# A change to a kernel

A Trainium2 kernel in raw Bass. Each change is traced through the code before it is run; then its result is given, and at the end why.

## The inputs

From the reference program:

~~~python
kernel_name = 'mk_flamingo_gated_d2_seqx_r4_65e72b'
~~~

The reference program's inputs, by name, type and shape:

~~~text
x: float32 [16, 256, 256]
ctx_1024: float32 [16, 256, 256]
g_xattn: float32 [2]
g_ffn: float32 [2]
L0_ffn_w_gate: float32 [704, 256]
L0_ffn_w_up: float32 [704, 256]
L0_ffn_w_down: float32 [256, 704]
L1_ffn_w_fc: float32 [1024, 256]
L1_ffn_b_fc: float32 [1024]
L1_ffn_w_proj: float32 [256, 1024]
L1_ffn_b_proj: float32 [256]
~~~

## The kernel

This version passes the check below. Parts that the changes do not touch are left out, as marked.

~~~python
from contextlib import ExitStack
import numpy as np
import concourse.bass as bass
from concourse import mybir
F32 = mybir.dt.float32
F32R = mybir.dt.float32r
BF16 = mybir.dt.bfloat16
I32 = mybir.dt.int32
U16 = mybir.dt.uint16
ALU = mybir.AluOpType
ACT = mybir.ActivationFunctionType
X = mybir.AxisListType.X
P = 128
B, T, D = 16, 256, 256
C = T // P
KD = D // P
I0 = 704
HALF = I0 // 2
I1 = 1024
# ... lines 20 to 22 left out
KH1 = I1 // P
NH = 16
HD = D // NH
# ... lines 26 to 37 left out
        self.j, self.par = j, par
        self.i = j * 2 + par
    def shifted(self, n):
        q, par = divmod(self.par + n, 2)
        other = Batch(self.j + q if q else self.j, par)
        if isinstance(other.i, int) and not 0 <= other.i < B:
            return None
        return other
    def count(self, each, k):
        return self.j * (2 * each) + (self.par * each + k)
def upto(steps, b, name):
    return b.count(len(steps), steps.index(name) + 1)
# ... lines 50 to 60 left out
def build(nc, x, ctx_1024, g_xattn, g_ffn, w_gate_up, w_down, w_fc, b_fc, w_proj, b_proj,
# ... lines 62 to 64 left out
    out_v = out.rearrange("(b c p) d -> b p c d", c=C, p=P)
    with ExitStack() as keep:
        def sb(name, shape, dt, scope=keep, side="left"):
            return scope.enter_context(nc.sbuf_tensor(name, shape, dt, side=side))
        xres = sb("xres", [P, B * C, D], F32)
        ctx = sb("ctx", [P, B * C, D], F32)
        gates = sb("gates", [P, 4], F32)
# ... lines 72 to 74 left out
        w_proj_t = sb("w_proj_t", [P, KH1, D], BF16)
        bias3 = sb("bias3", [P, I1 + D], BF16)
        ones3 = sb("ones3", [P, P], BF16)
# ... lines 78 to 80 left out
        def tiles(t, b):
            return t[:, bass.ds(b.i * C, C), :]
# ... lines 83 to 103 left out
V_HID1 = ["amax", "pow2", "magic"]
# ... lines 105 to 117 left out
def build_main(nc, load, loaded, out_v, g_xattn, g_ffn, w_gate_up, w_down, w_fc, b_fc, w_proj, b_proj, ident, decay,
               rope_cos, rope_sin, alibi, xres, ctx, gates, idf, idb, neg_half, f_eps,
               w1h, w1l, w2t, dec, w_fc_t, w_proj_t, bias3, ones3, tiles, free_layer0_weights):
    with ExitStack() as keep:
# ... lines 122 to 128 left out
        def sem(name):
            return keep.enter_context(nc.semaphore(name))
# ... lines 131 to 206 left out
        w3_raw = low("w3_raw", [P, I1 // P * D], F32)
        rope_set.close()
        left.close()
        F_NB, F_NBH = C * D // QB1, C * I1 // QB1
        w4_raw = low("w4_raw", [P, C * I1], F32)
        w3_codes = low("w3_codes", [P, I1 // P * D], BF16)
        w4_codes = low("w4_codes", [P, C * I1], BF16)
        left.close()
        f_hup = low("f_hup", [P, C * I1], F32)
        f_ht = low("f_ht", [P, 2, C, KH1, P], BF16)
        f_h = low("f_h", [P, 2, C * I1], F32)
        f_hcode = low("f_hcode", [P, 2, C, I1], BF16)
# ... lines 219 to 227 left out
        f_y = high("f_y", [P, 2, C, D], F32)
        f_hmag = high("f_hmag", [P, 2, F_NBH], F32)
# ... lines 230 to 249 left out
        f_ps_fc = [psum(f"f_ps_fc{c}", [P, 2, 512]) for c in range(C)]
# ... lines 251 to 271 left out
        f_hmax = f_small[:, 128:128 + F_NBH]
        v_xln, v_mix, v_yln, v_out = sem("v_xln"), sem("v_mix"), sem("v_yln"), sem("x2_ready")
        g_const, g_ln_step, g_ln = sem("g_ln_constants"), sem("g_ln_step"), sem("g_ln")
        v_yscale, v_yround, v_low = sem("v_yscale"), sem("v_yround"), sem("v_yt_low")
        v_mul, v_hscale, v_hround = sem("v_mul"), sem("v_hscale"), sem("v_hround")
        g_xsum, g_ys, g_yq, g_hs, g_hq = (sem(f"g_{n}") for n in ("xsum", "ys", "yq", "hs", "hq"))
        a_sq, a_xn, a_yn, a_yt = sem("a_sq"), sem("a_xnorm"), sem("a_ynorm"), sem("a_yt_high")
        a_ymag, a_hmag = sem("a_ymag"), sem("a_hmag")
        a_ht_first = sem("a_first_hidden_part")
        a_silu, a_ht = sem("a_silu"), sem("a_ht")
        t_r, t_yt, t_gu, t_ht, t_o = sem("t_r"), sem("t_yt"), sem("t_gu"), sem("t_ht"), sem("t_o")
        alone = sem("waits_alone")
        gates_loaded, const_loaded, bias_loaded = sem("gates_loaded"), sem("const_loaded"), sem("bias_loaded")
        gates_ready, idb_ready, g_laid = sem("gates_ready"), sem("idb_ready"), sem("g_constants_laid")
        bias_part, bias_rest, bias_placed = sem("bias_part"), sem("bias_rest"), sem("bias_placed")
        w_loaded = [sem(f"{name}_loaded") for name, _ in W_PARTS]
        v_w = [sem(f"{name}_steps") for name, _ in W_PARTS]
        a_wmag = [sem(f"{name}_magnitude") for name, _ in W_PARTS]
        t_w1, a_w1, v_w1low, t_w2, a_w2 = (sem(n) for n in ("t_w1", "w1_high_ready", "w1_low_ready", "t_w2", "w2_ready"))
        w34_loaded = [sem(f"w{n}_loaded") for n in (3, 4)]
        v_w34, g_w34_up, g_w34, t_w34, a_w34 = (sem(n) for n in ("v_w34", "w34_up", "w34_codes_ready", "t_w34", "w3_ready"))
        v_w4 = sem("w4_ready")
        w1_turns = [(kc, n0) for kc in range(KD) for n0 in (0, 4)] + [(kc, 8) for kc in range(KD)]
        def w1_span(k):
            kc, n0 = w1_turns[k]
            return kc, slice(n0 * P, min(n0 + 4, 2 * I0 // P) * P)
# ... lines 298 to 304 left out
        last = Batch(B // 2 - 1, 1)
        a_tables, a_bias_split = sem("tables_loaded"), sem("bias_split")
        a_laid = [sem("even_stack_laid_out"), sem("odd_stack_laid_out")]
        a_v_aug_laid = sem("v_aug_laid_out")
        a_v_qk, a_g_qk, a_v_max, a_v_out = sem("v_qk"), sem("g_qk"), sem("v_max"), sem("a_v_out")
        a_t_t, a_t_m, a_t_s, a_t_pv, a_t_out, a_t_mt = (sem(f"a_{n}") for n in ("t_t", "t_m", "t_s", "t_pv", "t_out", "t_mt"))
        a_v, a_t, a_exp, a_pv, a_mt = (sem(f"a_{n}") for n in ("a_v", "a_t", "a_exp", "a_pv", "a_mt"))
        a_max_row = [sem("even_max_rows"), sem("odd_max_rows")]
        a_alone = sem("a_waits_alone")
        f_v_ln, f_g_rstd, f_v_shift, f_a_norm = sem("f_v_ln"), sem("f_rstd_ready"), sem("f_shift_ready"), sem("f_normed")
        f_v_in, f_g_up, f_v_code = sem("f_v_in"), sem("f_xup_ready"), sem("f_xcode_ready")
# ... lines 316 to 321 stand in the diff
        f_a_stats, f_g_var = sem("f_a_stats"), sem("f_g_var")
        def f_blocks(t):
            return t.rearrange("p (q e) -> p q e", e=QB1)
        def f_spread(t, n):
            return t.unsqueeze(2).to_broadcast([P, n, QB1])
        last = Batch(B // 2 - 1, 1)
        lead = [Batch(n // 2, n % 2) for n in range(FFN_AHEAD)]
        def v_qk_steps(b):
            return V_QK if b.shifted(-1) else V_QK_FIRST
# ... lines 331 to 336 left out
        def _(sp):
            w1_v = w_gate_up.rearrange("(n p) d -> p n d", p=P)
            sp.dma_start(w_raw[WA][:, :].rearrange("p (n d) -> p n d", d=D), w1_v[:, 0:8, :]).then_inc(w_loaded[WA], 16)
            load(sp, first)
            sp.dma_start(w_raw[WB][:, :].rearrange("p (n d) -> p n d", d=D), w1_v[:, 8:, :]).then_inc(w_loaded[WB], 16)
            load(sp, second)
            sp.dma_start(w_raw[W2][:, :].rearrange("p (n d) -> p n d", d=I0),
                         w_down.rearrange("(n p) d -> p n d", p=P)).then_inc(w_loaded[W2], 16)
            sp.dma_start(a_cos[:, :], rope_cos).then_inc(a_tables, 16)
            sp.dma_start(a_sin[:, :], rope_sin).then_inc(a_tables, 16)
            sp.dma_start(a_bias[:, :], alibi).then_inc(a_tables, 16)
            def l0_load_next(b):
                if b.shifted(-2):
                    sp.wait_ge(loaded[b.par], b.j * 32)
                    load(sp, b)
            def at_place_max(b):
                sp.wait_ge(a_mt, b.count(1, 1))
                for half in range(2):
                    row = half * SLOT + R_MAX
                    sp.dma_start(a_stack_t[b.par][row:row + 1, 0, :, :].bitcast(F32),
                                 a_neg_max_t[half:NH:2, b.par, :].bitcast(F32)).then_inc(a_max_row[b.par], 16)
                if not b.shifted(-1):
                    sp.dma_start(w3_raw[:, :].rearrange("p (n d) -> p n d", d=D),
                                 w_fc.rearrange("(n p) d -> p n d", p=P)).then_inc(w34_loaded[0], 16)
                if b.shifted(1) and not b.shifted(2):
                    sp.dma_start(w4_raw[:, :].rearrange("p (n d) -> p n d", d=I1),
                                 w_proj.rearrange("(n p) d -> p n d", p=P)).then_inc(w34_loaded[1], 16)
            def ff_store(b):
# ... lines 365 to 370 stand in the diff
            over_batches(sp, l0_load_next)
            sp.wait_ge(bias_part, 3)
            sp.wait_ge(g_laid, 4)
            for part in range(3):
# ... lines 375 to 380 stand in the diff
        def _(pe):
            def turn_w1(k):
                kc, n0 = w1_turns[k]
                part = WA if n0 < 8 else WB
                pe.wait_ge(v_w[part], len(V_W))
                if k >= 4:
                    pe.wait_ge(v_w1low, k - 3)
                for m, n in enumerate(range(n0, min(n0 + 4, 2 * I0 // P))):
                    at = (n - (0 if n0 < 8 else 8)) * D + kc * P
                    ins = nc.tensor.transpose(ps_gu[:, k % 4, m * P:(m + 1) * P], w_raw[part][:, at:at + P], idf[:, :])
                ins.then_inc(t_w1, 1)
            def turn_w2(k):
# ... lines 393 to 396 left out
                bank = (ps_ta, ps_tb)[k % 2]
                for m in range(4):
# ... lines 399 to 401 left out
                    ins = nc.tensor.transpose(bank[0:rows, m * P:(m + 1) * P], w_raw[W2][:, at:at + rows], idf[:, :])
                ins.then_inc(t_w2, 1)
            def turn_w34(k):
# ... lines 405 to 408 left out
                bank = a_ps_m[:, at].rearrange("p a t -> p (a t)").bitcast(BF16)
                for m in range(8):
                    if n == 0:
                        ins = nc.tensor.transpose(bank[:, m * P:(m + 1) * P],
                                                  w3_codes[:, m * D + at * P:m * D + (at + 1) * P], idb[:, :])
                    else:
                        col = (m % 2) * I1 + (4 * at + m // 2) * P
                        ins = nc.tensor.transpose(bank[:, m * P:(m + 1) * P], w4_codes[:, col:col + P], idb[:, :])
                ins.then_inc(t_w34, 1)
# ... lines 418 to 427 left out
            def l0_turn_input(b):
# ... lines 429 to 431 left out
                elif not b.shifted(-2):
                    pe.wait_ge(v_low, b.shifted(-1).count(1, 1))
                elif b.shifted(1):
                    pe.wait_ge(v_mix, b.shifted(1).count(1, 1))
                bank = flat(ps_r[:, :, :])
                for kc in range(KD):
                    for c in range(C):
                        ins = nc.tensor.transpose(bank[:, (kc * C + c) * P:(kc * C + c + 1) * P],
                                                  yq[:, c, kc * P:(kc + 1) * P], idf[:, :])
                ins.then_inc(t_yt, 1)
            def l0_gate_up(b):
# ... lines 443 to 446 left out
                for u in range(4):
                    c, half, slot = u // 2, u % 2, u % 2
# ... lines 449 to 453 left out
                    elif b.shifted(-1):
                        pe.wait_ge(v_mul, b.shifted(-1).count(4, u + 3))
                    for which in range(2):
                        at = which * I0 + half * HALF
                        cols = slice(at, at + HALF)
                        into = ps_gu[:, 2 * slot + which, 0:HALF]
                        for kc in range(KD):
                            nc.tensor.matmul(into, yth[:, kc, c, :], w1h[:, kc, cols], start=kc == 0, stop=False)
                            nc.tensor.matmul(into, yth[:, kc, c, :], w1l[:, kc, cols], start=False, stop=False)
                            ins = nc.tensor.matmul(into, ytl[:, kc, c, :], w1h[:, kc, cols], start=False, stop=kc == KD - 1)
                    ins.then_inc(t_gu, 1)
            def l0_turn_hidden(b, g):
# ... lines 466 to 472 left out
                elif b.shifted(-1):
                    pe.wait_ge(a_ht, b.shifted(-1).count(4, g + 3))
                bank = (ps_ta, ps_tb)[g % 2]
                for n in range(KH0 // 2):
                    k = first_k + n
                    rows = P if k < KH0 - 1 else LAST0
                    ins = nc.tensor.transpose(bank[0:rows, n * P:(n + 1) * P],
                                              hq[:, c * I0 + k * P:c * I0 + k * P + rows], idf[:, :])
                ins.then_inc(t_ht, 1)
            def l0_down(b, g):
# ... lines 483 to 489 left out
                for n in range(KH0 // 2):
# ... lines 491 to 494 left out
                    ins = nc.tensor.matmul(ps_o[:, c, :], hqt[0:rows, g, n, :], w2t[0:rows, k, :],
                                           start=k == 0, stop=k == KH0 - 1)
                ins.then_inc(t_o, 1)
# ... lines 498 to 518 left out
            def at_turn(b, g):
                if g == 0:
                    pe.wait_ge(a_g_qk, upto(g_qk_steps(b), b, "q_lo"))
                if g >= 2:
                    pe.wait_ge(a_t, b.count(TG, g - 1))
                elif b.shifted(-1) and g == 0:
                    pe.wait_ge(a_v_max, b.shifted(-1).count(MU, M_LAST_IN_T + 1))
                elif b.shifted(-2):
                    pe.wait_ge(a_exp, b.shifted(-2).count(SU, U_LAST_IN_T + 1))
                which = g % 2
                for n in range(2):
                    pair = 2 * (g // 2) + n
                    for c in range(C):
                        ins = nc.tensor.transpose(
                            a_ps_t[:, g % 2, (n * C + c) * P:(n * C + c + 1) * P],
                            a_stack[:, b.par, which, c, 2 * pair:2 * pair + 2, :].rearrange("p h s -> p (h s)"), idf[:, :])
                ins.then_inc(a_t_t, 1)
            def at_scores_for_max(b, m):
                quad, c, half = m // 4, m // 2 % 2, m % 2
                rows = slice(half * SLOT, (half + 1) * SLOT)
# ... lines 539 to 541 left out
                elif m == 1:
                    pe.wait_ge(a_t, b.count(TG, TG - 1))
                elif m == 2 and b.shifted(-1):
                    pe.wait_ge(a_mt, b.shifted(-1).count(1, 1))
                elif b.shifted(-1):
                    pe.wait_ge(a_v_max, b.shifted(-1).count(MU, MU))
                for n in range(2):
                    pair = 2 * quad + n
                    ins = nc.tensor.matmul(max_bank(m)[:, n, :], a_stack_t[b.par][rows, 0, pair, c * P:(c + 1) * P],
                                           a_stack_t[b.par][rows, 1, pair, :], start=True, stop=True)
                ins.then_inc(a_t_m, 1)
            def at_turn_max(b):
                pe.wait_ge(a_v_max, b.count(MU, MU))
                for c in range(C):
                    ins = nc.tensor.transpose(a_ps_m[0:NH, 0, 0, c * P:(c + 1) * P], a_maxima[:, b.par, c, :], idf[:, :])
                ins.then_inc(a_t_mt, 1)
            def at_scores(b, u):
                quad, kc, half = u // 4, u // 2 % 2, u % 2
                rows = slice(half * SLOT, (half + 1) * SLOT)
# ... lines 561 to 564 left out
                elif u >= 2:
                    pe.wait_ge(a_exp, b.count(SU, last_in_score_bank(b, u) + 1))
                elif u < 2 and b.shifted(-1):
                    pe.wait_ge(a_exp, b.shifted(-1).count(SU, SU + u - 1))
                for n in range(2):
                    pair = 2 * quad + n
                    ins = nc.tensor.matmul(score_bank(b, u)[:, n, :], a_stack_t[b.par][rows, 1, pair, kc * P:(kc + 1) * P],
                                           a_stack_t[b.par][rows, 0, pair, :], start=True, stop=True)
                ins.then_inc(a_t_s, 1)
            def at_times_v(b, g):
# ... lines 575 to 578 left out
                if kc == 0:
                    if quad >= 2:
                        pe.wait_ge(a_pv, b.count(4, quad - 1))
                    elif b.shifted(-1):
                        pe.wait_ge(a_v_out, upto(V_OUT, b.shifted(-1), f"share{quad}"))
                for n in range(4):
                    ins = nc.tensor.matmul(a_ps_pv[32 * n:32 * n + 32, quad % 2, 0:T], a_v_aug[:, b.par, kc, 4 * quad + n, :],
                                           a_probs[:, (2 * g + n % 2) % 8, n // 2, :], start=kc == 0, stop=kc == 1)
                ins.then_inc(a_t_pv, 1)
            def at_turn_out(b):
                pe.wait_ge(a_pv, b.count(4, 4))
                for c in range(C):
                    for quad in range(4):
                        ins = nc.tensor.transpose(a_ps_pv[:, c, quad * P:(quad + 1) * P], a_pv_t[:, quad, c * P:(c + 1) * P],
                                                  idf[:, :])
                    ins.then_inc(a_t_out, 1)
            def at_body(b):
                nxt = b.shifted(1)
                if not nxt:
                    at_turn_max(b)
                    pe.wait_ge(a_mt, B)
# ... lines 600 to 627 left out
                if not nxt:
                    pe.wait_ge(v_w4, 2)
                    pe.wait_ge(bias_placed, 48)
                    ff_fc(lead[0], 0)
                    ff_fc(lead[0], 1)
                at_times_v(b, PG - 1)
            def ff_turn_input(b):
# ... lines 635 to 637 left out
                if b.shifted(-3):
                    pe.wait_ge(f_a_h, b.shifted(-3).count(C, 1))
                bank = f_ps_x.bitcast(BF16)
                for kc in range(KD):
                    for c in range(C):
                        ins = nc.tensor.transpose(bank[:, (kc * C + c) * P:(kc * C + c + 1) * P],
                                                  f_xcode[:, b.par, c, kc * P:(kc + 1) * P], idb[:, :])
                ins.then_inc(f_t_x, 1)
            def ff_fc(b, u):
                c, half = u // 2, u % 2
                cols = slice(half * 512, (half + 1) * 512)
                if u == 0:
                    pe.wait_ge(f_a_x, b.count(1, 1))
                if b.shifted(-1):
                    pe.wait_ge(f_a_gelu, b.shifted(-1).count(4, u + 1))
                elif u >= 2:
                    pe.wait_ge(a_exp, SU * B)
                nc.tensor.matmul(f_ps_fc[u // 2][:, u % 2, :], ones3[:, :], bias3[:, cols], start=True, stop=False)
                for kc in range(KD):
                    ins = nc.tensor.matmul(f_ps_fc[u // 2][:, u % 2, :], f_xt[:, b.par, kc, c, :], w_fc_t[:, kc, cols],
                                           start=False, stop=kc == KD - 1)
                ins.then_inc(f_t_fc, 1)
            def ff_turn_hidden(b, c):
                pe.wait_ge(f_v_hcode, b.count(C, c + 1))
                if c == 0 and b.shifted(2):
                    pe.wait_ge(f_a_x, b.shifted(2).count(1, 1))
                if c == 1 and not b.shifted(-1):
                    pe.wait_ge(a_v_out, len(V_OUT) * B)
                if b.shifted(-1):
                    pe.wait_ge(f_a_h, b.shifted(-1).count(C, c + 1))
                for k in range(KH1):
# ... lines 669 to 674 stand in the diff
                if c == 0 and not b.shifted(-1):
                    pe.wait_ge(a_v_out, len(V_OUT) * B)
                nc.tensor.matmul(f_ps_o[:, c, :], ones3[:, :], bias3[:, I1:I1 + D], start=True, stop=False)
                pe.wait_ge(f_a_h, b.count(C, c + 1))
                for k in range(KH1):
                    ins = nc.tensor.matmul(f_ps_o[:, c, :], f_ht[:, b.par, c, k, :], w_proj_t[:, k, :],
                                           start=False, stop=k == KH1 - 1)
                ins.then_inc(f_t_o, 1)
            def ff_body(b):
                prv, fwd = b.shifted(-1), b.shifted(2)
# ... lines 685 to 697 stand in the diff
                    ff_turn_input(b.shifted(3))
                ff_turn_hidden(b, 1)
            pe.wait_ge(const_loaded, 32)
            l0_decayed_sum(first)
            l0_decayed_sum(second)
            for k in range(4):
                turn_w1(k)
            l0_decayed_sum(third)
            l0_turn_input(first)
# ... lines 707 to 709 left out
            pe.wait_ge(v_mul, last.count(4, 4))
            for g in range(TG):
                at_turn(first, g)
            l0_turn_hidden(last, 0)
            l0_turn_hidden(last, 1)
            at_scores_for_max(first, 0)
            at_scores_for_max(first, 1)
            l0_down(last, 0)
            l0_turn_hidden(last, 2)
            at_scores_for_max(first, 2)
            at_scores_for_max(first, 3)
            l0_down(last, 1)
            l0_turn_hidden(last, 3)
            at_scores_for_max(first, 4)
            l0_down(last, 2)
            at_scores_for_max(first, 5)
            l0_down(last, 3)
            for m in range(6, MU):
                at_scores_for_max(first, m)
            pe.wait_ge(v_out, B)
            over_batches(pe, at_body)
            ff_fc(lead[0], 2)
            ff_fc(lead[0], 3)
            ff_turn_input(lead[1])
            for u in range(4):
                ff_fc(lead[1], u)
# ... lines 736 to 743 stand in the diff
                act.wait_ge(v_w[part], upto_w("times"))
                nc.scalar.activation(w_mag[part][:, :], w_raw[part][:, :], ACT.Abs, scale=FP4_LIFT).then_inc(a_wmag[part], 1)
            def w1_high(k):
                kc, cols = w1_span(k)
                act.wait_ge(t_w1, k + 1)
                nc.scalar.copy(w1h[:, kc, cols], ps_gu[:, k % 4, 0:cols.stop - cols.start]).then_inc(a_w1, 1)
            def w2_out(k):
                act.wait_ge(t_w2, k + 1)
                bank = (ps_ta, ps_tb)[k % 2]
                for m in range(2):
                    rows = P if 2 * k + m < KH0 - 1 else LAST0
                    ins = nc.scalar.copy(w2t[0:rows, 2 * k + m, :], bank[0:rows, m * D:(m + 1) * D])
                ins.then_inc(a_w2, 1)
# ... lines 757 to 765 left out
            def l0_square(b):
# ... lines 767 to 769 left out
                nc.scalar.activation(sq[:, b.par], tiles(ctx, b), ACT.Square).then_inc(a_sq, 1)
            def l0_x_norm(b):
# ... lines 772 to 774 left out
                for c in range(C):
                    nc.scalar.activation(xn[:, b.par, c, :], tiles(xres, b)[:, c, :], ACT.Identity,
                                         bias=shift[:, b.par, 0, c:c + 1], scale=rstd[:, b.par, 0, c:c + 1]).then_inc(a_xn, 1)
            def l0_y_norm(b):
                act.wait_ge(g_ln, b.count(1, 3))
                act.sem_inc(alone, 1)
                for c in range(C):
                    nc.scalar.activation(yn[:, b.par, c, :], tiles(xres, b)[:, c, :], ACT.Identity,
# ... lines 783 to 793 left out
            def l0_hidden_out(b, g):
# ... lines 795 to 797 left out
                bank = (ps_ta, ps_tb)[g % 2]
                if g == 0:
                    nc.scalar.copy(hqt[:, 0, 0], bank[:, 0:P]).then_inc(a_ht_first, 1)
                    nc.scalar.copy(hqt[:, 0, 1:3].rearrange("p a b -> p (a b)"), bank[:, P:3 * P]).then_inc(a_ht, 1)
                elif g % 2 == 0:
                    nc.scalar.copy(hqt[:, g].rearrange("p a b -> p (a b)"), bank[:, 0:3 * P]).then_inc(a_ht, 1)
                else:
                    nc.scalar.copy(hqt[0:LAST0, g, 2, :], bank[0:LAST0, 2 * P:3 * P])
                    nc.scalar.copy(hqt[:, g, 0:2].rearrange("p a b -> p (a b)"), bank[:, 0:2 * P]).then_inc(a_ht, 1)
            def l0_y_magic(b):
                act.wait_ge(g_ys, b.count(1, 1))
                if b.shifted(-1):
                    act.wait_ge(v_yround, upto(V_ROUND, b.shifted(-1), "codes"))
                nc.scalar.activation(ymag[:, :], ys[:, :], ACT.Abs, scale=FP4_LIFT).then_inc(a_ymag, 1)
            def l0_hidden_magic(b):
                act.wait_ge(g_hs, b.count(1, 1))
                if b.shifted(-1):
                    act.wait_ge(v_hround, upto(V_ROUND, b.shifted(-1), "codes"))
# ... lines 816 to 854 left out
            def at_v_of(b):
                if b.shifted(-2):
                    act.wait_ge(a_t_pv, b.shifted(-2).count(PG, PG))
                elif b.i == 0:
                    act.wait_ge(a_v_aug_laid, 1)
                nc.scalar.copy(a_v_aug[:, b.par, :, :, 0:HD].rearrange("p c h d -> p (c h) d"),
                               tiles(ctx, b).rearrange("p c (h d) -> p (c h) d", d=HD)).then_inc(a_v, 1)
# ... lines 862 to 868 left out
            def at_exponent(b, u):
# ... lines 870 to 872 left out
                elif b.shifted(-1):
# ... lines 874 to 949 left out
            def ff_body(b):
                fwd = b.shifted(2)
# ... lines 952 to 997 left out
            for g in range(4):
                l0_hidden_out(last, g)
# ... lines 1000 to 1010 left out
        def _(pool):
# ... lines 1012 to 1015 left out
            def w34_round(n):
                raw, codes = ((w3_raw, w3_codes), (w4_raw, w4_codes))[n]
                magic_b = f_spread(bfp[:, n, :], C * I1 // QB1)
                pool.wait_ge(v_w34, 3 * n + 3)
                nc.gpsimd.tensor_tensor(f_blocks(raw[:, :]), f_blocks(raw[:, :]), magic_b, ALU.add).then_inc(g_w34_up, 1)
                pool.wait_ge(g_w34_up, n + 1)
                nc.gpsimd.tensor_tensor(f_blocks(codes[:, :]), f_blocks(raw[:, :]), magic_b, ALU.subtract).then_inc(g_w34, 1)
            def l0_ln_step(x_b, y_b):
                ln = slice(0 if x_b else 1, 2 if y_b else 1)
                at = x_b or y_b
                step = x_b.count(1, 0) if x_b else y_b.count(1, 2)
                if x_b:
                    pool.wait_ge(v_xln, upto(V_LN, x_b, "aggr1"))
                    if x_b.shifted(-2):
                        pool.wait_ge(a_xn, x_b.shifted(-2).count(C, C))
                if y_b:
                    pool.wait_ge(v_yln, upto(V_LN, y_b, "aggr1"))
# ... lines 1033 to 1035 left out
                nc.gpsimd.tensor_tensor(var[:, ln], mv[:, p, ln, :, 1], eps[:, ln], ALU.add).then_inc(g_ln_step, 1)
# ... lines 1037 to 1039 left out
                nc.gpsimd.tensor_tensor(neg_rstd[:, ln], rstd[:, p, ln], minus_one[:, ln], ALU.mult).then_inc(g_ln_step, 1)
                pool.wait_ge(g_ln_step, 3 * step + 3)
                nc.gpsimd.tensor_tensor(shift[:, p, ln], mv[:, p, ln, :, 0], neg_rstd[:, ln], ALU.mult).then_inc(g_ln, 1)
            def l0_x_sum(b):
                pool.wait_ge(v_mix, b.count(1, 1))
                nc.gpsimd.tensor_tensor(tiles(xres, b), tiles(xres, b), mix[:, b.par], ALU.add).then_inc(g_xsum, 1)
            def l0_y_scaled(b):
                pool.wait_ge(v_yscale, upto(V_SCALE, b, "rinv"))
                if b.shifted(-1):
                    pool.wait_ge(v_yround, upto(V_ROUND, b.shifted(-1), "up"))
                nc.gpsimd.tensor_tensor(blocks(ys[:, :]), blocks(flat(yn[:, b.par])), spread(yrinv[:, b.par], NBY),
                                        ALU.mult).then_inc(g_ys, 1)
            def l0_y_quantised(b):
                pool.wait_ge(v_yround, upto(V_ROUND, b, "codes"))
                if b.shifted(-1):
                    pool.wait_ge(t_yt, b.shifted(-1).count(1, 1))
                nc.gpsimd.tensor_tensor(blocks(flat(yq[:, :, :])), blocks(ycode[:, :]), spread(yscale[:, b.par], NBY),
                                        ALU.mult).then_inc(g_yq, 1)
            def l0_hidden_scaled(b):
                pool.wait_ge(v_hscale, upto(V_SCALE, b, "rinv"))
                if b.shifted(-1):
                    pool.wait_ge(v_hround, upto(V_ROUND, b.shifted(-1), "up"))
                nc.gpsimd.tensor_tensor(blocks(hs[:, :]), blocks(h[:, :]), spread(hrinv[:, b.par], NBH), ALU.mult).then_inc(g_hs, 1)
            def l0_hidden_quantised(b):
                pool.wait_ge(v_hround, upto(V_ROUND, b, "codes"))
                if b.shifted(-1):
                    pool.wait_ge(t_ht, b.shifted(-1).count(4, 4))
                nc.gpsimd.tensor_tensor(blocks(hq[:, :]), blocks(hcode[:, :]), spread(hscale[:, b.par], NBH),
                                        ALU.mult).then_inc(g_hq, 1)
# ... lines 1069 to 1091 left out
            def at_low_part(b, which):
                pool.wait_ge(a_v_qk, upto(v_qk_steps(b), b, ("q_hi", "k_hi")[which]))
# ... lines 1094 to 1097 left out
            def at_k_parts(b):
                kb = tiles(ctx, b).rearrange("p c d -> p (c d)")
                if not b.shifted(-1):
                    pool.wait_ge(a_tables, 48)
                nc.gpsimd.tensor_tensor(a_part_cos[:, 1, :], kb, a_cos[:, :], ALU.mult).then_inc(a_g_qk, 1)
                nc.gpsimd.tensor_tensor(a_part_sin[:, 1, :], kb, a_sin[:, :], ALU.mult).then_inc(a_g_qk, 1)
            def at_rstd(b):
                pool.wait_ge(a_v_qk, upto(v_qk_steps(b), b, "var"))
                nc.gpsimd.tensor_tensor(a_rstd[:, b.par], a_var[:, b.par], neg_half[:, :], ALU.pow).then_inc(a_g_qk, 1)
            def at_q_parts(b):
                qb = a_qn[:, :, :].rearrange("p c d -> p (c d)")
                pool.wait_ge(a_v_qk, upto(v_qk_steps(b), b, "norm1"))
                nc.gpsimd.tensor_tensor(a_part_cos[:, 0, :], qb, a_cos[:, :], ALU.mult).then_inc(a_g_qk, 1)
                nc.gpsimd.tensor_tensor(a_part_sin[:, 0, :], qb, a_sin[:, :], ALU.mult).then_inc(a_g_qk, 1)
            def at_body(b):
# ... lines 1113 to 1119 left out
                elif b.shifted(1):
                    w34_round(0)
                    w34_round(1)
            def ff_input_rstd(b):
                var = f_var[:, b.par]
                if b.shifted(-ON_VECTOR):
                    pool.wait_ge(f_a_stats, b.shifted(-ON_VECTOR).count(2 * C, 2 * C))
                    nc.gpsimd.tensor_tensor(f_var_eps[:, b.par], var, f_eps[:, :], ALU.add).then_inc(f_g_var, 1)
                    pool.wait_ge(f_g_var, b.shifted(-ON_VECTOR).count(1, 1))
                    var = f_var_eps[:, b.par]
                else:
                    pool.wait_ge(f_v_ln, upto(V_LN1, b, "var"))
# ... lines 1132 to 1134 left out
            def ff_input_up(b):
                pool.wait_ge(f_v_in, upto(V_IN1, b, "magic"))
                if b.shifted(-1):
                    pool.wait_ge(f_v_code, b.shifted(-1).count(1, 1))
                nc.gpsimd.tensor_tensor(f_blocks(f_xup[:, :]), f_blocks(f_xn[:, b.par]), f_spread(f_xmag[:, b.par], F_NB),
                                        ALU.add).then_inc(f_g_up, 1)
            def ff_hidden_up(b):
                pool.wait_ge(f_v_hid, upto(V_HID1, b, "magic"))
                if b.shifted(-1):
                    pool.wait_ge(f_v_hcode, b.shifted(-1).count(C, C))
                nc.gpsimd.tensor_tensor(f_blocks(f_hup[:, :]), f_blocks(f_h[:, b.par]), f_spread(f_hmag[:, b.par], F_NBH),
                                        ALU.add).then_inc(f_g_hup, 1)
# ... lines 1147 to 1153 stand in the diff
                    ff_input_rstd(lead[5])
                if b.shifted(6):
                    ff_input_rstd(b.shifted(6))
            nc.gpsimd.memset(f_eps[:, :], EPS)
            nc.gpsimd.memset(neg_half[:, :], -0.5).then_inc(g_laid, 1)
            nc.gpsimd.memset(eps[:, :, :], EPS).then_inc(g_const, 1)
            nc.gpsimd.memset(minus_one[:, :, :], -1.0).then_inc(g_const, 1)
            nc.gpsimd.memset(pow_half[:, :, :], -0.5).then_inc(g_const, 1)
            nc.gpsimd.memset(bias3[:, :], 0.0).then_inc(g_laid, 1)
            nc.gpsimd.memset(ones3[:, :], 0.0).then_inc(g_laid, 1)
            pool.wait_ge(g_laid, 3)
            nc.gpsimd.memset(ones3[0:3, :], 1.0).then_inc(g_laid, 1)
# ... lines 1166 to 1185 left out
            l0_hidden_quantised(last)
# ... lines 1187 to 1202 left out
        def _(dve):
            def l0_stats_of(b, ln, done):
                p = b.par
                for c in range(C):
                    nc.vector.bn_stats(stats[:, p, ln, c, :], tiles(xres, b)[:, c, :]).then_inc(done, 1)
# ... lines 1208 to 1210 left out
                for c in range(C):
                    dve.wait_ge(done, upto(V_LN, b, f"stats{c}"))
# ... lines 1213 to 1218 left out
            def l0_x_mix(b):
# ... lines 1220 to 1223 left out
                nc.vector.scalar_tensor_tensor(flat(mix[:, b.par]), flat(ps_r[:, :, :]), gates[:, 0:1], flat(xn[:, b.par]),
                                               ALU.mult, ALU.mult).then_inc(v_mix, 1)
# ... lines 1226 to 1229 left out
            def l0_scales_of(b, amax, rinv, done):
                dve.wait_ge(done, upto(V_SCALE, b, "amax"))
                nc.vector.tensor_scalar(amax, amax, 1.0 / 6.0, 1e-12, ALU.mult, ALU.max).then_inc(done, 1)
                dve.wait_ge(done, upto(V_SCALE, b, "scale"))
# ... lines 1234 to 1241 left out
            def l0_y_round(b):
                dve.wait_ge(a_ymag, b.count(1, 1))
                nc.vector.scalar_tensor_tensor(yup[:, :], ymag[:, :], FP4_FLOOR, ys[:, :], ALU.max, ALU.add).then_inc(v_yround, 1)
                dve.wait_ge(v_yround, upto(V_ROUND, b, "up"))
# ... lines 1246 to 1253 left out
            def l0_multiply(b, u):
                c, half = u // 2, u % 2
# ... lines 1256 to 1258 left out
                at = c * I0 + half * HALF
                nc.vector.tensor_tensor(h[:, at:at + HALF], sg[:, u, :], ps_gu[:, 2 * (u % 2) + 1, 0:HALF],
                                        ALU.mult).then_inc(v_mul, 1)
# ... lines 1262 to 1268 left out
            def l0_hidden_up(b):
                dve.wait_ge(a_hmag, b.count(1, 1))
                nc.vector.scalar_tensor_tensor(hup[:, :], hmag[:, :], FP4_FLOOR, hs[:, :], ALU.max, ALU.add).then_inc(v_hround, 1)
            def l0_hidden_codes(b):
                dve.wait_ge(v_hround, upto(V_ROUND, b, "up"))
# ... lines 1274 to 1276 left out
            def l0_add_ffn(b):
                dve.wait_ge(t_o, b.count(4, 4))
                nc.vector.scalar_tensor_tensor(tiles(xres, b), ps_o[:, :, :], gates[:, 2:3], tiles(xres, b),
                                               ALU.mult, ALU.add).then_inc(v_out, 1)
# ... lines 1281 to 1368 left out
            def w34_magic(n):
# ... lines 1370 to 1376 left out
                nc.vector.tensor_scalar(to, to, TINY, BFP_MAGIC, ALU.max, ALU.mult).then_inc(v_w34, 1)
            def w4_out(at):
                dve.wait_ge(t_w34, at + 3)
                nc.vector.tensor_copy(w_proj_t[:, 4 * at:4 * at + 4, :].rearrange("p k n -> p (k n)"),
# ... lines 1381 to 1394 left out
            def at_qk_a(b):
                p = b.par
                for c in range(C):
                    nc.vector.bn_stats(a_stats[:, p, c, :], tiles(xres, b)[:, c, :]).then_inc(a_v_qk, 1)
                for c in range(C):
                    dve.wait_ge(a_v_qk, upto(v_qk_steps(b), b, f"stats{c}"))
                    dve.sem_inc(a_alone, 1)
                    nc.vector.bn_aggr(a_mv[:, p, c, :], a_stats[:, p, c, :]).then_inc(a_v_qk, 1)
                dve.wait_ge(a_v_qk, upto(v_qk_steps(b), b, "aggr1"))
                nc.vector.tensor_scalar(a_var[:, p], a_mv[:, p, :, 1], EPS, None, ALU.add).then_inc(a_v_qk, 1)
            def at_qk_norm(b):
                p = b.par
                dve.wait_ge(a_g_qk, upto(g_qk_steps(b), b, "rstd"))
                nc.vector.tensor_scalar(a_rstd4[:, p], a_rstd[:, p], HD ** -0.5, None, ALU.mult).then_inc(a_v_qk, 1)
                dve.wait_ge(a_v_qk, upto(v_qk_steps(b), b, "rstd4"))
                for c in range(C):
                    nc.vector.tensor_scalar(a_qn[:, c, :], tiles(xres, b)[:, c, :], a_mv[:, p, c, 0:1],
                                            a_rstd4[:, p, c:c + 1], ALU.subtract, ALU.mult).then_inc(a_v_qk, 1)
            def at_halves(t, which):
                return t[:, which, :].rearrange("p (h a d) -> p h a d", a=2, d=HD // 2)
            def at_rope(b, which):
                dve.wait_ge(a_g_qk, upto(g_qk_steps(b), b, ("q_sin", "k_sin")[which]))
                nc.vector.tensor_tensor(at_halves(a_roped, which), at_halves(a_part_cos, which), at_halves(a_part_sin, which)[:, :, ::-1, :],
                                        ALU.add).then_inc(a_v_qk, 1)
            def at_high_part(b, which):
                step = (R_HI2, HD)[which]
                dve.wait_ge(a_v_qk, upto(v_qk_steps(b), b, ("rope_q", "rope_k")[which]))
# ... lines 1422 to 1430 left out
            def at_row_max(b, m):
                quad, c, half = m // 4, m // 2 % 2, m % 2
# ... lines 1433 to 1435 left out
                nc.vector.tensor_reduce(a_maxima[:, b.par, c, 4 * quad + half:4 * quad + half + 3:2], max_bank(m), X,
                                        ALU.max).then_inc(a_v_max, 1)
            def at_add_attention(b):
                for c in range(C):
                    bank = a_ps_pv[:, c, :].rearrange("p (h s) -> p h s", s=2 * HD)
                    dve.wait_ge(a_t_out, b.count(2, c + 1))
                    nc.vector.reciprocal(a_denom[:, c, :], bank[:, :, HD]).then_inc(a_v_out, 1)
                for c in range(C):
                    bank = a_ps_pv[:, c, :].rearrange("p (h s) -> p h s", s=2 * HD)
                    dve.wait_ge(a_v_out, upto(V_OUT, b, f"recip{c}"))
                    nc.vector.tensor_tensor(a_attn[:, c, :].rearrange("p (h d) -> p h d", d=HD), bank[:, :, 0:HD],
                                            a_denom[:, c, :].unsqueeze(2).to_broadcast([P, NH, HD]), ALU.mult).then_inc(a_v_out, 1)
                dve.wait_ge(a_v_out, upto(V_OUT, b, "share1"))
                nc.vector.scalar_tensor_tensor(tiles(xres, b).rearrange("p c d -> p (c d)"), a_attn[:, :, :].rearrange("p c d -> p (c d)"),
                                               gates[:, 1:2], tiles(xres, b).rearrange("p c d -> p (c d)"),
                                               ALU.mult, ALU.add).then_inc(a_v_out, 1)
# ... lines 1452 to 1471 left out
            def ff_input_stats(b):
                p = b.par
                for c in range(C):
                    nc.vector.bn_stats(f_stats[:, p, c, :], tiles(xres, b)[:, c, :]).then_inc(f_v_ln, 1)
# ... lines 1476 to 1478 left out
                for c in range(C):
                    dve.wait_ge(f_v_ln, upto(V_LN1, b, f"stats{c}"))
                    dve.sem_inc(f_alone, 1)
                    nc.vector.bn_aggr(f_mv[:, p, c, :], f_stats[:, p, c, :]).then_inc(f_v_ln, 1)
                dve.wait_ge(f_v_ln, upto(V_LN1, b, "aggr1"))
                nc.vector.tensor_scalar(f_var[:, p], f_mv[:, p, :, 1], EPS, None, ALU.add).then_inc(f_v_ln, 1)
            def ff_input_shift(b):
# ... lines 1486 to 1489 left out
                nc.vector.scalar_tensor_tensor(f_shift[:, b.par], mean, unit, f_rstd[:, b.par],
                                               ALU.mult, ALU.mult).then_inc(f_v_shift, 1)
            def ff_norm(b):
                dve.wait_ge(f_v_shift, b.count(1, 1))
                dve.wait_ge(f_g_up, b.shifted(-2).count(1, 1))
                for c in range(C):
                    nc.vector.tensor_scalar(f_xn[:, b.par, c * D:(c + 1) * D], tiles(xres, b)[:, c, :], f_rstd[:, b.par, c:c + 1],
                                            f_shift[:, b.par, c:c + 1], ALU.mult, ALU.add).then_inc(f_a_norm, 1)
            def ff_input_magic(b):
                if b.shifted(-1):
                    dve.wait_ge(f_v_in, upto(V_IN1, b.shifted(-1), "magic"))
                dve.wait_ge(f_a_norm, b.count(C, C))
                nc.vector.tensor_reduce(f_xmax, f_blocks(f_xn[:, b.par]), X, ALU.max, apply_absolute_value=True).then_inc(f_v_in, 1)
                dve.wait_ge(f_v_in, upto(V_IN1, b, "amax"))
# ... lines 1504 to 1507 left out
                dve.wait_ge(f_v_in, upto(V_IN1, b, "pow2"))
                nc.vector.tensor_scalar(f_xmag[:, b.par], f_xmax, TINY, BFP_MAGIC, ALU.max, ALU.mult).then_inc(f_v_in, 1)
            def ff_input_codes(b):
# ... lines 1511 to 1513 left out
                nc.vector.tensor_tensor(f_xcode[:, b.par].rearrange("p c (q e) -> p (c q) e", e=QB1),
                                        f_blocks(f_xup[:, :]), f_spread(f_xmag[:, b.par], F_NB), ALU.subtract).then_inc(f_v_code, 1)
            def ff_hidden_magic(b):
                p = b.par
                if b.shifted(-1):
                    dve.wait_ge(f_v_hid, upto(V_HID1, b.shifted(-1), "magic"))
                dve.wait_ge(f_a_gelu, b.count(4, 4))
                nc.vector.tensor_reduce(f_hmax, f_blocks(f_h[:, p]), X, ALU.max, apply_absolute_value=True).then_inc(f_v_hid, 1)
                dve.wait_ge(f_v_hid, upto(V_HID1, b, "amax"))
                nc.vector.tensor_scalar(f_hmax.bitcast(I32), f_hmax.bitcast(I32), 0x7F800000, None,
                                        ALU.bitwise_and).then_inc(f_v_hid, 1)
                if b.shifted(-2):
# ... lines 1526 to 1533 stand in the diff
                half = slice(c * I1, (c + 1) * I1)
                mags = slice(c * F_NBH // C, (c + 1) * F_NBH // C)
                nc.vector.tensor_tensor(f_blocks(f_hcode[:, b.par, c]), f_blocks(f_hup[:, half]),
                                        f_spread(f_hmag[:, b.par, mags], F_NBH // C), ALU.subtract).then_inc(f_v_hcode, 1)
            def ff_add_ffn(b):
                dve.wait_ge(f_t_o, b.count(C, C))
# ... lines 1540 to 1545 stand in the diff
                    ff_add_ffn(b.shifted(-2))
                if b.shifted(1):
                    ff_hidden_magic(b.shifted(1))
                if b.shifted(5):
                    ff_input_shift(b.shifted(5))
# ... lines 1551 to 1556 stand in the diff
            dve.wait_ge(const_loaded, 32)
            nc.vector.tensor_copy(idb[:, :], idf[:, :]).then_inc(idb_ready, 1)
            w_scale(WA)
            l0_x_stats(first)
            w_times(WA)
            l0_x_stats(second)
            w_scale(WB)
            dve.wait_ge(gates_ready, 1)
            l0_x_mix(first)
# ... lines 1566 to 1587 left out
            dve.wait_ge(t_gu, last.count(4, 4))
# ... lines 1589 to 1593 left out
            l0_hidden_up(last)
            l0_hidden_codes(last)
            l0_add_ffn(last.shifted(-1))
# ... lines 1597 to 1601 left out
            for m in range(MU):
                at_row_max(first, m)
                if m == 5:
                    l0_add_ffn(last)
# ... lines 1606 to 1609 left out
            dve.wait_ge(a_g_qk, len(G_QK) * B)
            dve.wait_ge(a_t, TG * B)
# ... lines 1612 to 1627 left out
            ff_input_shift(lead[3])
            ff_norm(lead[3])
            ff_input_stats(lead[4])
            ff_input_codes(lead[2])
            ff_input_magic(lead[3])
            ff_input_shift(lead[4])
            ff_hidden_magic(lead[0])
            at_last_pv_out(last)
            ff_input_stats(lead[5])
# ... lines 1637 to 1643 stand in the diff
    lag = t[None, :] - t[:, None]
    near = np.where(lag >= 0, DECAY ** np.maximum(lag, 0).astype(np.float64), 0.0)
    far = DECAY ** (lag + P).astype(np.float64)
    decay = np.stack([near, far], axis=1).astype(f32)
    inv_freq = (1.0 / f32(10000.0) ** (np.arange(0, HD, 2, dtype=f32) / f32(HD))).astype(f32)
    freqs = np.outer(np.arange(T, dtype=f32), inv_freq)
    cos, sin = np.cos(freqs), np.sin(freqs)
    per_head = [np.concatenate([cos, cos], 1), np.concatenate([sin, -sin], 1)]
    cos_t, sin_t = (np.tile(a, (1, NH)).reshape(C, P, D).transpose(1, 0, 2).reshape(P, C * D).astype(f32) for a in per_head)
# ... lines 1653 to 1658 left out
def kernel(x, ctx_1024, g_xattn, g_ffn, L0_ffn_w_gate, L0_ffn_w_up, L0_ffn_w_down,
# ... lines 1660 to 1662 left out
    arrays = {
        "x": np.asarray(x).reshape(B * T, D), "ctx_1024": np.asarray(ctx_1024).reshape(B * T, D),
# ... lines 1665 to 1672 left out
    out = nc.dram_tensor("out_x", (B * T, D), F32, kind="ExternalOutput").ap()
    build(nc, *args, out)
    r = run_bass_kernel_spmd(nc, [arrays], core_ids=[0])
    return r.results[0]["out_x"].reshape(B, T, D)
~~~

## The check

Each version is built for the chip and then run in the instruction-level simulator with its race detector on. The run must end, and the outputs must be finite and agree with the reference within bounds. A version can fail by a data race, a semaphore race, a deadlock, NaN or inf, wrong values, a read of memory that it has not written, or a refusal by the build. The simulator fills memory that was never written with NaN and refuses most reads of bytes that still belong to an earlier tile. The race detector takes semaphore waits and drains, with what follows from them, as order. Queue order serves between TensorE's matmuls and transposes, except in the row-tile case below; on another engine it does not order a compute instruction's write after an earlier compute instruction's read, whatever the distance. It also counts as data races, when nothing orders them, two engines on one PSUM bank and 32-partition quadrant, reads included; two matmuls from different row tiles of one tiling mode into one bank and quadrant; and two Pool instructions in which different Q7 cores both read or both write the same 16 partitions, the cores being counted from each operand's start partition. A wait on an engine's compute instruction covers its earlier compute instructions. Most reads of SBUF or PSUM bytes last written under another tensor's name are refused, padding included.

## Change 1, to the kernel above

~~~diff
--- before.py
+++ after.py
@@ -316,6 +316,7 @@
         f_v_hid, f_g_hup, f_v_hcode, f_v_y = sem("f_v_hid"), sem("f_hup_ready"), sem("f_hcode_ready"), sem("f_v_y")
         f_t_x, f_t_fc, f_t_h, f_t_o = sem("f_t_x"), sem("f_t_fc"), sem("f_t_h"), sem("f_t_o")
         f_a_x, f_a_gelu, f_a_h = sem("f_a_x"), sem("f_a_gelu"), sem("f_a_h")
+        f_last_stored, f_v_last_up = sem("last_halves_stored"), sem("last_hup_ready")
         f_stored = [sem("even_rows_stored"), sem("odd_rows_stored")]
         f_stores_begun = sem("stores_begun")
         f_alone = sem("f_waits_alone")
@@ -365,6 +366,11 @@
                 if b.shifted(-2):
                     sp.wait_ge(f_stored[b.par], b.j * 16)
                     sp.sem_inc(f_stores_begun, 1)
+                if not b.shifted(1):
+                    for c in range(C):
+                        sp.wait_ge(f_v_y, b.count(1, 1 + c))
+                        sp.dma_start(out_v[b.i][:, c], f_y[:, b.par, c]).then_inc(f_last_stored, 16)
+                    return
                 sp.wait_ge(f_v_y, b.count(1, 1))
                 sp.sem_inc(f_stores_begun, 1)
                 sp.dma_start(out_v[b.i], f_y[:, b.par]).then_inc(f_stored[b.par], 16)
@@ -375,6 +381,7 @@
                 sp.dma_start(bias3[part:part + 1, :].rearrange("o (q n) -> o q n", n=P), bparts[:, part, :]).then_inc(bias_placed, 16)
             over_batches(sp, at_place_max)
             over_batches(sp, ff_store)
+            sp.wait_ge(f_last_stored, C * 16)
             for s in f_stored:
                 sp.wait_ge(s, 16 * (B // 2))
         @block.tensor
@@ -669,6 +676,14 @@
                     ins = nc.tensor.transpose(f_ps_h[c][:, :].bitcast(BF16)[:, k * P:(k + 1) * P],
                                               f_hcode[:, b.par, c, k * P:(k + 1) * P], idb[:, :])
                 ins.then_inc(f_t_h, 1)
+            def ff_last_proj(b, c):
+                bank = f_ps_fc[c][:, 0, 0:D]
+                pe.wait_ge(f_a_gelu, b.count(4, 4))
+                nc.tensor.matmul(bank, ones3[:, :], bias3[:, I1:I1 + D], start=True, stop=False)
+                pe.wait_ge(f_a_h, b.count(C, c + 1))
+                for k in range(KH1):
+                    ins = nc.tensor.matmul(bank, f_ht[:, b.par, c, k, :], w_proj_t[:, k, :], start=False, stop=k == KH1 - 1)
+                ins.then_inc(f_t_o, 1)
             def ff_proj(b, c):
                 if c == 0 and b.shifted(-1):
                     pe.wait_ge(f_v_y, b.shifted(-1).count(1, 1))
@@ -685,13 +700,16 @@
                 if fwd:
                     ff_fc(fwd, 0)
                     ff_fc(fwd, 1)
+                if fwd and not fwd.shifted(1):
+                    ff_fc(fwd, 2)
+                    ff_fc(fwd, 3)
                 if prv:
                     ff_proj(prv, 0)
-                if fwd:
+                if fwd and fwd.shifted(1):
                     ff_fc(fwd, 2)
                 if prv:
                     ff_proj(prv, 1)
-                if fwd:
+                if fwd and fwd.shifted(1):
                     ff_fc(fwd, 3)
                 ff_turn_hidden(b, 0)
                 if b.shifted(3):
@@ -736,8 +754,8 @@
             at_turn_out(last)
             ff_turn_input(lead[2])
             over_batches(pe, ff_body, FFN_AHEAD, FFN_BEHIND)
-            ff_proj(last, 0)
-            ff_proj(last, 1)
+            ff_last_proj(last, 0)
+            ff_last_proj(last, 1)
         @block.scalar
         def _(act):
             def w_magnitude(part):
@@ -1147,7 +1165,8 @@
             def ff_body(b):
                 if not b.shifted(-1):
                     ff_input_up(b.shifted(3))
-                ff_hidden_up(b)
+                if b.shifted(1):
+                    ff_hidden_up(b)
                 if b.shifted(-1) and b.shifted(3):
                     ff_input_up(b.shifted(3))
                 if not b.shifted(-1):
@@ -1526,8 +1545,17 @@
                     dve.wait_ge(f_v_hcode, b.shifted(-2).count(C, C))
                 dve.wait_ge(f_v_hid, upto(V_HID1, b, "pow2"))
                 nc.vector.tensor_scalar(f_hmag[:, p], f_hmax, TINY, BFP_MAGIC, ALU.max, ALU.mult).then_inc(f_v_hid, 1)
+            def ff_last_up(b, c):
+                half = slice(c * I1, (c + 1) * I1)
+                mags = slice(c * F_NBH // C, (c + 1) * F_NBH // C)
+                dve.wait_ge(f_v_hid, upto(V_HID1, b, "magic"))
+                dve.wait_ge(f_v_hcode, b.shifted(-1).count(C, C))
+                nc.vector.tensor_tensor(f_blocks(f_hup[:, half]), f_blocks(f_h[:, b.par, half]),
+                                        f_spread(f_hmag[:, b.par, mags], F_NBH // C), ALU.add).then_inc(f_v_last_up, 1)
             def ff_hidden_codes(b, c):
-                if c == 0:
+                if not b.shifted(1):
+                    dve.wait_ge(f_v_last_up, c + 1)
+                elif c == 0:
                     dve.wait_ge(f_g_hup, b.count(1, 1))
                 if b.shifted(-2):
                     dve.wait_ge(f_t_h, b.shifted(-2).count(C, c + 1))
@@ -1540,6 +1568,11 @@
                 if b.shifted(-2):
                     dve.wait_ge(f_stored[b.par], b.j * 16)
                 nc.vector.scalar_tensor_tensor(f_y[:, b.par], f_ps_o[:, :, :], gates[:, 3:4], tiles(xres, b),
+                                               ALU.mult, ALU.add).then_inc(f_v_y, 1)
+            def ff_last_add(b, c):
+                dve.wait_ge(f_t_o, b.count(C, c + 1))
+                dve.wait_ge(f_stored[b.par], b.j * 16)
+                nc.vector.scalar_tensor_tensor(f_y[:, b.par, c], f_ps_fc[c][:, 0, 0:D], gates[:, 3:4], tiles(xres, b)[:, c, :],
                                                ALU.mult, ALU.add).then_inc(f_v_y, 1)
             def ff_body(b):
                 if b.shifted(-2):
@@ -1551,6 +1584,8 @@
                 if b.shifted(3):
                     ff_input_codes(b.shifted(3))
                 for c in range(C):
+                    if not b.shifted(1):
+                        ff_last_up(b, c)
                     ff_hidden_codes(b, c)
                 if b.shifted(4):
                     ff_input_magic(b.shifted(4))
@@ -1637,7 +1672,8 @@
             at_add_attention(last)
             over_batches(dve, ff_body, FFN_AHEAD, FFN_BEHIND)
             ff_add_ffn(last.shifted(-1))
-            ff_add_ffn(last)
+            for c in range(C):
+                ff_last_add(last, c)
 def constants():
     f32 = np.float32
     t = np.arange(P)
~~~

### Trace

1. The hunks in order.
 - Semaphores: `f_last_stored` and `f_v_last_up` are added.
 - SP `ff_store`: the last batch stores two halves of `f_y` on `f_last_stored`, then returns.
 - SP tail: `sp.wait_ge(f_last_stored, C * 16)` is added ahead of the `f_stored` loop.
 - PE: `ff_last_proj` writes `f_ps_fc[c][:, 0, 0:D]`. In `ff_body` the fc matmuls for the last batch move ahead of `ff_proj`, and the tail calls change.
 - Pool `ff_body`: `ff_hidden_up` is skipped for the last batch.
 - DVE: `ff_last_up` writes halves of `f_hup`, `ff_hidden_codes` gets another wait, `ff_last_add` writes halves of `f_y`, and the body and tail call them.

2. Numbers. B = 16, so `last = Batch(B // 2 - 1, 1)` is j = 7, par = 1, i = 15. `count(each, k)` is `j*2*each + par*each + k`. For the last batch `count(1, 1 + c)` is 14 + 1 + 1 + c, so 16 and 17. `count(C, c + 1)` with C = 2 is 28 + 2 + c + 1, so 31 and 32. `shifted(1)` is None for i = 15 alone, where the index is an int.

3. Does the moved `ff_fc` starve something? In the PE body of b = 13, fwd = 15, and `ff_fc(15, 2)` and `ff_fc(15, 3)` wait `f_a_gelu` at batch 14's counts 3 and 4. Batch 14's fc matmuls were issued in the PE body of b = 12. The ACT body order is left out, so whether ACT needs `ff_proj(12)` before those gelus cannot be read. No printed wait makes batch 14's gelus depend on batch 12's projection. This place shows no cycle.

4. `ff_last_proj` bank question: does TensorE write `f_ps_fc[c]` while ScalarE still reads it? `pe.wait_ge(f_a_gelu, b.count(4, 4))` is 56 + 4 + 4 = 64, all gelus of batch 15. The bank has no other reader afterwards except `ff_last_add`, which waits `f_t_o` at 31 for c = 0 and 32 for c = 1. c = 0 and c = 1 use `f_ps_fc[0]` and `f_ps_fc[1]`, each [P, 2, 512] fp32 and so two banks, hence separate banks. While DVE reads the bank of c = 0, PE writes only that of c = 1. `start=True` on the bias matmul clears the old bits of the bank; the Trainium skill's PSUM page says a first matmul clears the whole bank on the quadrants written, and no group there is still open. Closed.

5. Counts of `f_t_o`. Batches 0 to 14 give 30 increments, `ff_last_proj` gives 31 and 32. `ff_add_ffn(last.shifted(-1))` waits 30. These agree.

6. `f_hup` question: does DVE overwrite Pool's or its own earlier data? `ff_last_up` waits `f_v_hcode` at `b.shifted(-1).count(C, C)`: batch 14 gives 28 + 0 + 2 = 30, so the code reads of batch 14 have completed, and they followed Pool's write of batch 14 through `f_g_hup`. For c = 1 the write goes to the other half of `f_hup`, not that read by codes 0. `f_hmag` is ordered by the `f_v_hid` wait on "magic", and `f_h` through `f_a_gelu` before it. `ff_hidden_codes` then waits `f_v_last_up` at 1 and 2, meeting the same-engine read-after-write. The operands are SBUF fp32 tensors on VectorE, as Pool had them. Closed.

7. Pool skip: `f_g_hup` now ends at 15. The printed reader is `dve.wait_ge(f_g_hup, b.count(1, 1))`, in the `elif` that the last batch no longer takes. Closed.

8. `ff_last_add`: it waits `f_stored[1]` at `b.j * 16` = 112, the stores of batches 1, 3, ..., 13, seven of them. It is reachable: 7 × 16 = 112. It writes `f_y[:, 1, c]`, increments `f_v_y` to 16 and then 17. One PSUM tensor input, one SBUF, gates in SBUF: the PSUM page allows one PSUM tensor input. `f_y` halves go to SP, which waits 16 and 17. Closed.

9. SP last store. With c = 0 and 1 the DMAs read disjoint halves and write disjoint columns of `out_v[15]`, each incrementing `f_last_stored` by 16, total 32. The only wait is for 32, `C * 16`, so both must have landed. The branch `return`s before `sp.dma_start(out_v[b.i], f_y[:, b.par]).then_inc(f_stored[b.par], 16)`. So batch 15 adds nothing to `f_stored[1]`.

10. What then does the unchanged tail ask? After `sp.wait_ge(f_last_stored, C * 16)` stands `for s in f_stored:` with `sp.wait_ge(s, 16 * (B // 2))`, which is 128 for both. First trips: batch 0 raises `f_stored[0]` to 16, batch 1 raises `f_stored[1]` to 16. Middle: batches 6 and 7 bring each to 64. End: batch 14 brings `f_stored[0]` to 8 × 16 = 128, and batch 13 brings `f_stored[1]` to 112. Batch 15 goes to `f_last_stored`.

11. Can 16 more arrive on `f_stored[1]`? The printed `ff_store` is the only place that increments it, and the passing code's 8 stores of 16 give exactly 128 for each parity, so its tail wait needs no other source. The `return` is taken because `b.shifted(1)` is None for the peeled last batch; were the last batch not peeled, `f_last_stored` would never be written correctly, so the change relies on it. The wait on 128 then stands at 112 with nothing left in flight, and SP never reaches the end of its program.

12. Weighing. The orderings of the new writes on `f_hup`, `f_y` and `f_ps_fc` close on the printed waits, so no race is found to come first. The hang is certain on every schedule: all the output is stored, the other engines end, and SP remains at `f_stored[1] >= 128`. The forecast is a run that does not end.

Verdict before the run: it deadlocks (chance of passing: 3 in 100).

### Result

The version deadlocked.

~~~text
DeadlockException: Deadlock detected!
simulate(): machine quiescent with 5 timeline(s) still parked — deadlock:
  The program has branches, so an instruction said to be still to come may never run.
  Core 0: SP is stuck at I-8183 (UnconditionalBranch, just after kernel.py:372): odd_rows_stored (Sem210) is 112 and must be >= 128. Everything found on this core that adds to it has run; SP I-189 (DMACopy, kernel.py:376) is the last in program order.
  Core 0: PE is stuck at I-8191 (EventSemaphore, just after kernel.py:685): barrier_Pool_Activation_PE_DVE_SP_release (Sem97) is 0 and must be >= 1. PL I-8198 (EventSemaphore) would add 4, but comes 1 instruction after I-8197, where PL is stuck.
  Core 0: PL is stuck at I-8197 (EventSemaphore, just after kernel.py:1163): barrier_Pool_Activation_PE_DVE_SP_gather (Sem96) is 3 and must be >= 4. SP I-8194 (Drain, just after kernel.py:372) would add 1, but comes 1 instruction after I-8183, where SP is stuck.
  Core 0: ACT is stuck at I-8189 (EventSemaphore, just after kernel.py:953): barrier_Pool_Activation_PE_DVE_SP_release (Sem97) is 0 and must be >= 1. PL I-8198 (EventSemaphore) would add 4, but comes 1 instruction after I-8197, where PL is stuck.
  Core 0: DVE is stuck at I-8193 (EventSemaphore, just after kernel.py:1575): barrier_Pool_Activation_PE_DVE_SP_release (Sem97) is 0 and must be >= 1. PL I-8198 (EventSemaphore) would add 4, but comes 1 instruction after I-8197, where PL is stuck.
~~~

## Trying a fix

Step 10 found it: `odd_rows_stored` is `f_stored[1]`, and its 112 against the required 128 is SP's tail wait. PE, PL, ACT and DVE are held only at the closing barrier. A repair can ask each parity for the stores it receives: eight even, seven odd.

~~~diff
--- before.py
+++ after.py
@@ -383,6 +383,6 @@
             over_batches(sp, ff_store)
             sp.wait_ge(f_last_stored, C * 16)
-            for s in f_stored:
-                sp.wait_ge(s, 16 * (B // 2))
+            sp.wait_ge(f_stored[0], 16 * (B // 2))
+            sp.wait_ge(f_stored[1], 16 * (B // 2 - 1))
         @block.tensor
         def _(pe):
~~~

Even batches supply 128 and odd batches up to 13 supply 112, while `f_last_stored` covers both halves of batch 15 with 32, so every store is still awaited and SP can reach the closing barrier. The message shows SP past its wait on `f_last_stored`, so both final stores landed. The remaining risk is a value or end-of-run complaint that the deadlock hid. The printed waits on `f_hup`, `f_y` and `f_ps_fc` order the new accesses, so a pass is likely. Chance of passing: 90 in 100.

The patched version passed the check.

The pass confirms that the closing waits can now be met and that the check finds no second fault; it was not run on a chip. The patch cures the fault: the odd total matches the seven stores left. It gives up neither an overlap nor a part of the change. The new odd wait adds no order, since `ff_store` already waits for 112 before batch 15's halves. The printed code shows no other place to mend.

## Why change 1 failed

The rule: a semaphore wait can end only if the increments that remain in the program reach its count, and a DMA adds only to the semaphore that it names. Before the change, batch 15 made the eighth odd store, so one total served both parities.

A chip would hang too (not run): the Trainium skill's page on debugging hangs names unsatisfiable semaphore waits as a cause.

The trace in hindsight. The forecast before the first run was right. Steps 9 to 11 decided it. Step 12 is false in "the other engines end": the message shows PE, PL, ACT and DVE parked at the closing barrier. The other counts recompute: 31 and 32 on `f_t_o`, 64 on `f_a_gelu`, 30 on `f_v_hcode`, 16 and 17 on `f_v_y`. Step 3 rested on ACT's left-out body order. The patched version's pass shows no deadlock there in the simulator, and no race reported on the new `f_hup`, `f_y` and `f_ps_fc` accesses that steps 4, 6 and 8 closed.

To carry over. When a change drops an increment of a semaphore or moves it to another, recount every wait on the old semaphore, the closing ones included, against the increments that remain.
